# A change to a kernel

A Trainium2 kernel in raw Bass. Each change is traced through the code before it is run; then its result is given, and at the end why.

## The inputs

From the reference program:

~~~python
kernel_name = 'mk_gnn_preln_d4_gnn_r8_bb3ce4'
~~~

The reference program's inputs, by name, type and shape:

~~~text
x: float32 [6250, 64]
src: int32 [206250]
dst: int32 [206250]
edge_type_8: int32 [206250]
edge_weight: float32 [206250]
L0_gnn_W: float32 [64, 64]
L0_gnn_att_src: float32 [4, 16]
L0_gnn_att_dst: float32 [4, 16]
L0_gnn_bias: float32 [64]
L0_gnn_gamma: float32 [64]
L0_gnn_beta: float32 [64]
L1_gnn_weight: float32 [64, 64]
L1_gnn_bias: float32 [64]
L2_gnn_W: float32 [64, 64]
L2_gnn_b: float32 [64]
L3_gnn_basis1: float32 [4, 64, 64]
L3_gnn_comp1: float32 [8, 4]
L3_gnn_root1: float32 [64, 64]
L3_gnn_bias1: float32 [64]
L3_gnn_basis2: float32 [4, 64, 64]
L3_gnn_comp2: float32 [8, 4]
L3_gnn_root2: float32 [64, 64]
L3_gnn_bias2: float32 [64]
~~~

## The kernel

This version passes the check below. Parts that the changes do not touch are left out, as marked.

~~~python
import concourse.bass as bass
from concourse import mybir
from contextlib import ExitStack
NODES = 6250
EDGES = 206250
DIM = 64
HEADS = 4
CH = DIM // HEADS
RELS = 8
BASES = 4
SLOPE = 0.2
EPS = 1e-5
P = 128
WINDOWS = -(-NODES // P)
# ... lines 15 to 17 left out
LASTW = WINDOWS - 1
# ... lines 19 to 31 left out
CPW = WINDOWS + 1
COLV = WINDOWS + 2
GS = (10, 8, 8, 8, 8, 8)
G0 = (0, 10, 18, 26, 34, 42)
NG = len(GS)
assert sum(GS) == CPW
# ... lines 38 to 48 left out
def is_zero(dx):
    return isinstance(dx, int) and dx == 0
def gnn_stack(nc, x, src, dst, etype, eweight, w0, att_src, att_dst, bias0, gamma0, beta0, w1t, b1, w2t, b2,
              basis1, comp1, root1, bias1, basis2, comp2, root2, bias2, out):
    f32, i32, bf16 = mybir.dt.float32, mybir.dt.int32, mybir.dt.bfloat16
    ALU, ACT, AX = mybir.AluOpType, mybir.ActivationFunctionType, mybir.AxisListType
# ... lines 55 to 60 stand in the diff
        def sb(name, shape, dt=f32):
            return ctx.enter_context(nc.sbuf_tensor(name, shape, dt))
        def sem(name):
            return ctx.enter_context(nc.semaphore(name))
        X = sb("X", [P, WINDOWS, DIM])
# ... lines 66 to 69 left out
        Hp = sb("Hp", [P, WINDOWS, TW], bf16)
# ... lines 71 to 78 left out
        csA = sb("csA", [P, WINDOWS * CPW], bf16)
        cdtA = sb("cdtA", [P, WINDOWS * CPW], bf16)
        cdA = sb("cdA", [P, WINDOWS * CPW], bf16)
        ewB = sb("ewB", [P, WINDOWS * CPW])
        csA3, cdtA3, cdA3 = (v[:, :].rearrange("p (w c) -> p w c", w=WINDOWS) for v in (csA, cdtA, cdA))
        typS = Y[:, :, :].rearrange("p w c -> p (w c)")[:, 0:WINDOWS * CPW // 2].bitcast(bf16)
# ... lines 85 to 100 left out
        pidx = sb("pidx", [P, 6])
# ... lines 102 to 125 left out
        class Carve:
            def __init__(self, at=0):
                self.at = at
            def take(self, n, dt=f32):
                size = n * (2 if dt is bf16 else 4)
                size = -(-size // 32) * 32
                a = self.at
                self.at += size
                assert self.at <= ARENA, self.at
                v = arena[:, a // 4:(a + size) // 4]
                if dt is not f32:
                    v = v.bitcast(dt)
                return v[:, 0:n]
# ... lines 139 to 151 left out
        cv = Carve()
# ... lines 153 to 155 left out
        rec_at = cv.at
        rec = cv.take(ECOLS * REC, bf16)
        rec3 = rec.rearrange("p (j f) -> p j f", f=REC)
        raw_at = cv.at
        E = cv.take(NJ * (EW + 3), bf16).rearrange("p (j c) -> p j c", j=NJ)
        cv.at = max(cv.at, raw_at + 3 * 6464)
        small_at = cv.at
# ... lines 163 to 165 left out
        keym, rank, rk, w2c, isd, gd, t37, r2, colv, slot, oe, oscan, zero37, u37 = (cv.take(NJ) for _ in range(14))
# ... lines 167 to 171 left out
        cdS = cv.take(3 * CPW, bf16).rearrange("p (t c) -> p t c", t=3)
        cb = cv.take(CPW, bf16)
        tcode = cv.take(2 * P, bf16)
        rc = Carve(raw_at)
        srcI, dstI, typI = (rc.take(COLS, i32) for _ in range(3))
# ... lines 177 to 183 left out
        fs, fe, fz = (rc.take(4 * WINDOWS)[0:32].rearrange("p (t w) -> p t w", t=4) for _ in range(3))
        f1, f2, f3, f4 = (rc.take(WINDOWS)[0:32] for _ in range(4))
        cnt_junk = rc.take(WINDOWS * CPW, bf16)
        cv = Carve()
        BC = [cv.take(2 * GS[0] * P, bf16) for _ in range(3)]
        OT = [cv.take(2 * GS[0] * P, bf16) for _ in range(3)]
        OD = [cv.take(GS[0] * P, bf16).rearrange("p (k n) -> p k n", n=P) for _ in range(3)]
        W3W = PARTS * (DIM + HEADS)
        W3 = [cv.take(GS[0] * W3W, bf16).rearrange("p (k c) -> p k c", c=W3W) for _ in range(2)]
        WV = DIM + HEADS
        Wf = [cv.take(GS[0] * WV).rearrange("p (k c) -> p k c", c=WV) for _ in range(2)]
        Rf = [cv.take(GS[0] * WV).rearrange("p (k c) -> p k c", c=WV) for _ in range(2)]
        mx = [cv.take(GS[0] * HEADS).rearrange("p (k c) -> p k c", c=HEADS) for _ in range(2)]
        cdw = cv.take(CPW)
# ... lines 198 to 203 left out
        cv = Carve()
        CD = [cv.take(GS[0] * P, bf16).rearrange("p (k n) -> p k n", n=P) for _ in range(3)]
        CS = [cv.take(GS[0] * P, bf16).rearrange("p (k n) -> p k n", n=P) for _ in range(3)]
        AB = [cv.take(GS[0] * P, bf16) for _ in range(3)]
        ccs, ccd = cv.take(CPW), cv.take(CPW)
        c_OM = cv.take(MC * P, bf16).rearrange("p (m n) -> p m n", m=MC)
        c_part = cv.take(WIDE)
        c_Gm = cv.take(MC * DIM).rearrange("p (m c) -> p m c", m=MC)
        c_Rm = cv.take(MC * DIM).rearrange("p (m c) -> p m c", m=MC)
# ... lines 213 to 219 stand in the diff
        RG = [cv.take(GS[0] * RW, bf16).rearrange("p (k c) -> p k c", c=RW) for _ in range(2)]
        r_cdw = cv.take(CPW)
        r_OM = cv.take(MC * 2 * P, bf16).rearrange("p (m n) -> p m n", m=MC)
        r_Gm = cv.take(MC * DIM).rearrange("p (m c) -> p m c", m=MC)
# ... lines 224 to 229 left out
        cv = Carve(2 * HTN)
        qsrc, qdst, qtyp, qew, qrel = (cv.take(COLS) for _ in range(5))
# ... lines 232 to 240 left out
        late_at = cv.at
# ... lines 242 to 248 left out
        qI = [rc.take(COLS, i32) for _ in range(2)]
        s_load, s_edges, s_x, s_xtail = sem("s_load"), sem("s_edges"), sem("s_x"), sem("s_xtail")
        s_dstrow = sem("s_dstrow")
        s_wts, s_wts3, s_wr = sem("s_wts"), sem("s_wts3"), sem("s_wr")
        s_const, s_pool, s_dve = sem("s_const"), sem("s_pool"), sem("s_dve")
        s_var, s_std, s_centered, s_squared = sem("s_var"), sem("s_std"), sem("s_centered"), sem("s_squared")
        s_h, s_h1, s_hrest, s_h2, s_hparts = sem("s_h"), sem("s_h1"), sem("s_hrest"), sem("s_h2"), sem("s_hparts")
        s_w, s_hT, s_hTc, s_y, s_yc = sem("s_w"), sem("s_hT"), sem("s_hTc"), sem("s_y"), sem("s_yc")
        s_stat, s_statT, s_statD, s_statA, s_runs = (sem(n) for n in (
            "s_stat", "s_statT", "s_statD", "s_statA", "s_runs"))
        s_c0, s_c0T, s_keys = sem("s_c0"), sem("s_c0T"), sem("s_keys")
        s_self, s_pself, s_t0, s_th = sem("s_self"), sem("s_pself"), sem("s_t0"), sem("s_th")
        s_held, s_table, s_begin, s_out = sem("s_held"), sem("s_table"), sem("s_begin"), sem("s_out")
        k_step, k_cum, k_pref, k_rank, k_free = (sem(n) for n in ("k_step", "k_cum", "k_pref", "k_rank", "k_free"))
        k_pool, k_ov, k_ovp, k_oe, k_slot = (sem(n) for n in ("k_pool", "k_ov", "k_ovp", "k_oe", "k_slot"))
        k_exp, k_perm, k_code, k_ew, k_cd = (sem(n) for n in ("k_exp", "k_perm", "k_code", "k_ew", "k_cd"))
# ... lines 265 to 277 stand in the diff
        q_gath = [[sem(f"q{n}_gath{s}") for s in range(STOP)] for n in range(6)]
        q_zp, q_zt, q_zc, q_zo = sem("q_zp"), sem("q_zt"), sem("q_zc"), sem("q_zo")
        KINDS = ("attention", "count", "weight", "relation", "relation")
        NN = WINDOWS * NG
# ... lines 282 to 290 left out
        def _(sp):
            sp.dma_start(X[:, 0:LASTW, :],
                         x[0:LASTW * P, :].rearrange("(w p) c -> p w c", p=P)).then_inc(s_x, 16)
            sp.wait_ge(s_xtail, 1)
            sp.dma_start(X[0:TAIL, LASTW, :], x[LASTW * P:NODES, :]).then_inc(s_x, 16)
            sp.dma_start(dstB_i, dst[0:1, :].to_broadcast((P, COLS))).then_inc(s_dstrow, 16)
            sp.dma_start(dstI, dst).then_inc(s_edges, 16)
            sp.dma_start(srcI, src).then_inc(s_edges, 16)
            sp.dma_start(typI, etype).then_inc(s_edges, 16)
            sp.dma_start(ewraw, eweight).then_inc(s_edges, 16)
            for n, v in enumerate((bias0, gamma0, beta0, b1, b2, bias1, bias2)):
                sp.dma_start(rows[:, n, :], v.rearrange("(a c) -> a c", a=1).to_broadcast((P, DIM))).then_inc(s_wts3, 16)
            for n, (b, c, rt) in enumerate(((basis1, comp1, root1), (basis2, comp2, root2))):
                for half in (slice(0, DIM), slice(DIM, P)):
                    sp.dma_start(basis[half, n, :, :], b.rearrange("b i o -> i b o")).then_inc(s_wts3, 16)
                    sp.dma_start(Wr[half, n, RELS, :], rt).then_inc(s_wts3, 16)
                sp.dma_start(comp[:, n, :, :].rearrange("p r b -> p (r b)"),
                             c.rearrange("r b -> (r b)").rearrange("(a c) -> a c", a=1)
                             .to_broadcast((P, RELS * BASES))).then_inc(s_wts3, 16)
            with sp.Fori(0, WINDOWS) as d:
                sp.wait_ge(k_tcode, d + 2)
                sp.dma_start(codes[bass.ds(d, 1)].rearrange("o t c n -> c (o t) n"),
                             tcode[0:CPW, :].rearrange("c (t n) -> c t n", t=2)).then_inc(k_tdma, 16)
            sp.wait_ge(s_t0, 1)
            sp.dma_start(t0.rearrange("(w p) c -> p w c", p=P), Y[:, :, :]).then_inc(s_table, 16)
            sp.wait_ge(s_runs, 1)
            runs = sp.value_load(runs_i[0:1, 0:1], min_val=1, max_val=2)
            sp.wait_ge(k_tdma, 16 * (WINDOWS + 1))
            with sp.If(runs > 1):
                for to, of in ((qrel.bitcast(i32), src), (qI[0], dst), (qI[1], etype), (qew, eweight)):
# ... lines 321 to 347 stand in the diff
            sp.dma_start(out[LASTW * P:NODES, :], X[0:TAIL, LASTW, :]).then_inc(s_load, 16)
            sp.wait_ge(s_load, 32)
            sp.wait_ge(s_table, 16 * 6)
        @block.gpsimd
        def _(pool):
# ... lines 353 to 365 left out
            made = 0
            for n in range(2):
                for b in range(BASES):
                    of_base = basis[:, n, b, :][:, None, :].to_broadcast((P, RELS, DIM))
                    of_relation = comp[:, n, :, b][:, :, None].to_broadcast((P, RELS, DIM))
# ... lines 371 to 373 left out
                    made += 1
                    pool.wait_ge(s_wr, made)
                    if b > 0:
                        pool.tensor_tensor(total, total, term, ALU.add).then_inc(s_wr, 1)
                        made += 1
                        pool.wait_ge(s_wr, made)
            PA, PC = 24, 3
            at = [None, 0]
            def plink(ins, hold=False):
                at[1] += 1
                ins.then_inc(k_pool, 1)
                pool.wait_ge(k_pool, at[0] + at[1])
                if hold:
                    pool.sem_inc(s_held, 1)
            def places(dx, first):
                at[0], at[1] = (0 if first else dx * (PA + PC) - PC), 0
                c = pool.value_load(c0i[0:1, bass.ds(dx, 1)], min_val=0, max_val=COLS - 1)
                plink(pool.tensor_tensor(w2c, w2[:, bass.ds(c, NJ)], pbase[:, 0:1].to_broadcast((P, NJ)), ALU.add))
                plink(pool.tensor_copy(tgc, tg32[:, bass.ds(c, NJ)]), True)
                plink(pool.tensor_scalar(isd, w2c, pbase[:, 1:2], None, ALU.is_equal))
# ... lines 394 to 420 left out
                plink(pool.tensor_scalar(u37, colv, -1.0, float(CPW), ALU.mult, ALU.add))
# ... lines 422 to 424 left out
                assert at[1] == PA
            def untyped_codes(dx, base):
                at[0], at[1] = base, 0
# ... lines 428 to 433 left out
                assert at[1] == PC
            pool.wait_ge(s_keys, 1)
            places(0, True)
            with pool.Fori(1, WINDOWS) as d:
# ... lines 438 to 442 left out
            def gather_all(n, table, width, by, tables, both=False):
                pool.wait_ge(s_table, 16 * tables)
                with pool.Fori(0, WINDOWS) as w:
                    with pool.Fori(0, COLS // STOP) as i:
                        for s in range(STOP):
# ... lines 448 to 452 left out
                            if both:
# ... lines 454 to 468 left out
            def split_few(of, rest, to, v, hi, mid, lo):
                mlink(pool.tensor_copy(to[:, :, hi:hi + v], of))
                mlink(pool.tensor_tensor(rest, of, to[:, :, hi:hi + v], ALU.subtract))
# ... lines 472 to 474 left out
            def lowest(order, dx, g, v):
                n = dx * NG + g
                sz = GS[g]
                pool.wait_ge(f_mid, order * NN + n + 1)
                pool.tensor_tensor(W3[g % 2][:, 0:sz, 2 * v:3 * v], Rf[g % 2][:, 0:sz, 0:v],
                                   W3[g % 2][:, 0:sz, v:2 * v], ALU.subtract).then_inc(f_low, 1)
            def few_bc(a, n):
                return a[:, :, None].to_broadcast((P, MC, n))
            pool.wait_ge(s_table, 16 * 2)
            pool.wait_ge(s_begin, 1)
            with pool.If(runs > 1):
                gather_all(1, t0, WIDE, 0, 2, True)
            with pool.Else():
# ... lines 488 to 490 left out
                for g in range(NG):
# ... lines 492 to 496 left out
                    if g == 4:
                        pool.wait_ge(f_mexp, 1)
                        for h in range(HEADS):
                            mlink(pool.tensor_tensor(
                                Wm[:, :, h * CH:(h + 1) * CH], Gm[:, :, h * CH:(h + 1) * CH],
                                Wm[:, :, DIM + h:DIM + h + 1].to_broadcast((P, MC, CH)), ALU.mult))
                        split_few(Wm, Gm[:, :, 0:WV], W3m, WV, 0, WV, 2 * WV)
                with pool.Fori(1, WINDOWS) as d:
# ... lines 505 to 507 left out
            pool.wait_ge(s_begin, 2)
# ... lines 509 to 516 left out
            pool.wait_ge(s_begin, 3)
# ... lines 518 to 531 left out
            for n in (3, 4):
                pool.wait_ge(s_table, 16 * (n + 2))
                pool.wait_ge(s_begin, n + 1)
# ... lines 535 to 545 left out
        def _(act):
            for n, v in enumerate((att_src, att_dst)):
                act.dma_start(att[:, n, :], v.rearrange("h c -> (h c)").rearrange("(a c) -> a c", a=1)
                              .to_broadcast((P, DIM))).then_inc(s_wts, 16)
# ... lines 550 to 600 left out
            def evict_turned(dx):
                act.wait_ge(k_tr, dx + 2)
                act.wait_ge(k_tdma, dx * 16 + 16)
                act.activation(tcode[0:CPW, :], psb[5][0:CPW, 0:2 * P], ACT.Copy).then_inc(k_tcode, 1)
# ... lines 605 to 624 left out
            def highest(order, dx, g, v):
                n = dx * NG + g
                act.wait_ge(f_whole, 2 * order * NN + n + 3)
                act.wait_ge(f_scat, 2 * order * NN + n + 2)
                act.activation(W3[g % 2][:, 0:GS[g], 0:v], Wf[g % 2][:, 0:GS[g], 0:v], ACT.Copy).then_inc(f_high, 1)
            def middle(order, dx, g, v):
                n = dx * NG + g
                act.wait_ge(f_rest, order * NN + n + 1)
# ... lines 633 to 638 left out
            act.wait_ge(s_begin, 1)
# ... lines 640 to 664 left out
            act.wait_ge(s_begin, 2)
            with act.If(runs < 2):
                with act.Fori(0, WINDOWS) as d:
                    for g in range(NG):
                        n = d * NG + g
                        act.wait_ge(f_gath, n + NN + 4)
                        act.wait_ge(f_scat, n + NN + 1)
# ... lines 672 to 679 left out
            act.wait_ge(s_begin, 3)
# ... lines 681 to 689 left out
            for n in (3, 4):
                o = n - 3
                act.wait_ge(s_begin, n + 1)
                with act.If(runs < 2):
                    def gathered(dx, g):
                        for i in range(GS[g] // 2):
                            q = G0[g] // 2 + i
                            act.wait_ge(r_gath, dx * (CPW // 2) + (o * WINDOWS * (CPW // 2) + q + 1))
                            if i == 0:
                                act.wait_ge(r_scat, dx * NG + (o * NN + g + 1))
                            act.activation(RG[g % 2][:, 2 * i:2 * i + 2, :].rearrange("p k c -> p (k c)"),
                                           ps[q % 2][:, 0:2 * RW], ACT.Copy).then_inc(r_ev, 1)
# ... lines 702 to 713 left out
                    def relate(dx, first, last):
                        for g in range(NG):
                            if g < NG - 1:
                                gathered(dx, g + 1)
                            elif not last:
                                gathered(dx + 1, 0)
                            if not first:
# ... lines 721 to 731 left out
                    with act.Fori(1, LASTW) as d:
# ... lines 733 to 741 left out
        def _(pe):
            def turn(n):
                width = (WIDE, DIM, DIM)[n]
                hT = hT_first if n == 0 else hT_later
                def flips(c):
                    v = n * CHUNKS + c
                    pe.wait_ge(s_hparts, 4 * n + (1 if c < 4 else 2))
# ... lines 749 to 780 left out
            def prefix(dx, j, first):
                pe.wait_ge(k_cum, dx * NJ + j + 1)
                here, i = ring_before(j, 4)
                if here or not first:
# ... lines 785 to 792 left out
            def permute(dx, j):
                pe.wait_ge(k_exp, dx * NJ + j + 1 + NJ)
                if j == 0 and not is_zero(dx):
# ... lines 796 to 802 left out
            def turn_codes(dx):
# ... lines 804 to 806 left out
                pe.transpose(psb[5][0:CPW, 0:P], cdS[:, 0, :], identb[:, :])
                pe.transpose(psb[5][0:CPW, P:2 * P], cdS[:, 2, :], identb[:, :]).then_inc(k_tr, 1)
            def sort_body(dx, first, last):
                for t in range(NJ + LAG):
# ... lines 811 to 816 left out
                    if t == 22 and not first:
# ... lines 818 to 821 left out
            with pe.Fori(1, LASTW) as d:
# ... lines 823 to 843 left out
            def add_all(n, v):
                with pe.Fori(0, WINDOWS) as w:
                    with pe.Fori(0, COLS) as i:
# ... lines 847 to 866 left out
            with pe.If(runs > 1):
                with pe.Fori(0, WINDOWS) as w:
                    with pe.Fori(0, COLS) as i:
# ... lines 870 to 872 left out
                                  start=False, stop=True).then_inc(q_mm, 1)
            pe.sem_inc(f_gath, 3)
            pe.sem_inc(f_scat, 3)
            def gather(order, dx, g, attends):
# ... lines 877 to 883 stand in the diff
                    to = bank_at(g, k)
                    for a in range(PARTS):
                        if c < WINDOWS:
                            rhs = Hp[:, c, a * v:(a + 1) * v]
                        else:
                            rhs = Hp[:, bass.ds(dx, 1), a * v:(a + 1) * v].rearrange("p w c -> p (w c)")
                        last = pe.matmul(to[:, 0:v], OT[g % 3][:, k * P:(k + 1) * P], rhs, start=(a == 0),
                                         stop=(a == PARTS - 1 and not attends))
                    if attends:
                        for a in range(PARTS):
                            last = pe.matmul(to[:, DIM:WIDE], OT[g % 3][:, (sz + k) * P:(sz + k + 1) * P],
                                             tab[:, bass.ds(dx * 24 + a * 8, 8)], start=False, stop=(a == PARTS - 1))
                last.then_inc(f_gath, 1)
            def scatter(order, dx, g, v, used):
# ... lines 898 to 900 left out
                pe.wait_ge(f_low, n + (order * NN + 3))
                pe.wait_ge(f_ohd, n + (2 * order * NN + 1))
# ... lines 903 to 914 left out
            def edge_pass(order, v, used, attends):
                def body(dx, last):
                    for g in range(NG):
                        if g < NG - 2:
                            gather(order, dx, g + 2, attends)
                        elif not last:
                            gather(order, dx + 1, g + 2 - NG, attends)
                        scatter(order, dx, g, v, used)
                gather(order, 0, 0, attends)
                gather(order, 0, 1, attends)
                with pe.Fori(0, LASTW) as d:
                    body(d, False)
                body(LASTW, True)
            pe.wait_ge(s_begin, 1)
# ... lines 929 to 932 left out
            def build(dx, g):
                n = dx * NG + g
                pe.wait_ge(f_ohd, n + (NN + 1))
                pe.wait_ge(f_whole, n + (NN + 1))
# ... lines 937 to 940 left out
                last.then_inc(f_gath, 1)
            def apply(dx, g):
# ... lines 943 to 945 left out
                pe.wait_ge(f_whole, n + (NN + 3))
                if g % 3 == 0:
                    pe.wait_ge(f_accout, dx * 2 + (2 * WINDOWS + h + 1))
                for k in range(GS[g]):
                    c = G0[g] + k
# ... lines 951 to 961 left out
            pe.wait_ge(s_begin, 2)
            with pe.If(runs > 1):
                add_all(2, DIM + 1)
            with pe.Else():
                build(0, 0)
                def count(dx, last):
                    for g in range(NG):
                        if g < NG - 1:
                            build(dx, g + 1)
                        elif not last:
                            build(dx + 1, 0)
                        apply(dx, g)
                with pe.Fori(0, LASTW) as d:
                    count(d, False)
                count(LASTW, True)
            turn(1)
            pe.wait_ge(s_begin, 3)
            with pe.If(runs > 1):
                add_all(3, WIDE)
            with pe.Else():
                edge_pass(1, DIM, 3 * DIM + 8, False)
            turn(2)
            for n in (3, 4):
                o = n - 3
                pe.wait_ge(s_begin, n + 1)
                with pe.If(runs > 1):
                    add_all(n + 1, RELS * DIM)
                with pe.Else():
# ... lines 990 to 996 stand in the diff
                            if not (is_zero(dx) and q < 2 and o == 0):
                                pe.wait_ge(r_ev, pairs + (q if q == 0 else q - 1))
                            for k in (2 * i, 2 * i + 1):
                                c = G0[g] + k
                                rhs = Hp[:, c, 0:RW] if c < WINDOWS else \
                                    Hp[:, bass.ds(dx, 1), 0:RW].rearrange("p w c -> p (w c)")
                                last = pe.matmul(ps[q % 2][:, (k % 2) * RW:(k % 2 + 1) * RW],
                                                 rOT[g % 3][:, k * P:(k + 1) * P], rhs, start=True, stop=True)
                            last.then_inc(r_gath, 1)
                    def scatter_typed(one_hot, rows_of, starts, stops):
                        for b in range(2):
                            for q in range(4):
                                last = pe.matmul(ps[2 + q][:, b * RW:(b + 1) * RW],
                                                 one_hot[32 * q:32 * q + 32, b * P:(b + 1) * P],
# ... lines 1011 to 1013 left out
                    def scatter_rows(dx, g):
                        n6 = dx * NG + g
                        pe.wait_ge(r_ev, dx * (CPW // 2) + (o * WINDOWS * (CPW // 2) + (G0[g] + GS[g]) // 2))
                        pe.wait_ge(r_oh, n6 + (o * NN + 1))
# ... lines 1018 to 1021 left out
                        last.then_inc(r_scat, 1)
                        if g == NG - 1:
# ... lines 1024 to 1027 left out
                            last.then_inc(r_sum, 1)
# ... lines 1029 to 1050 left out
                    def relate(dx, first, last):
                        for g in range(NG):
                            if g < NG - 1:
                                gather_rows(dx, g + 1)
                            elif not last:
                                gather_rows(dx + 1, 0)
                            if not first:
# ... lines 1058 to 1067 left out
                    with pe.Fori(1, LASTW) as d:
# ... lines 1069 to 1074 left out
        def _(dve):
# ... lines 1076 to 1080 left out
            def bc(a, n):
                return a[:, :, None].to_broadcast((*a.shape, n)) if len(a.shape) == 2 else \
                    a[:, :, :, None].to_broadcast((*a.shape, n))
            def along(n, m=WINDOWS):
                return rows[:, n, :][:, None, :].to_broadcast((P, m, DIM))
# ... lines 1086 to 1103 left out
            def split_h():
# ... lines 1105 to 1110 left out
                for h, ws in enumerate(HALVES):
                    dve.wait_ge(s_h2, 2 * n + h + 1)
                    dve.tensor_tensor(Hp[:, ws, 0:DIM], tmp[:, ws, :], Hp[:, ws, 2 * DIM:3 * DIM],
                                      ALU.subtract).then_inc(s_hparts, 1)
# ... lines 1115 to 1151 left out
            link(dve.tensor_copy(pidx[:, 0:1], pidx_i[:, :]))
            link(dve.tensor_scalar(pidx[:, 1:2], pidx[:, 0:1], 1.0, None, ALU.add))
            link(dve.tensor_scalar(pidx[:, 2:3], pidx[:, 0:1], float(P), None, ALU.mult))
            link(dve.tensor_scalar(pidx_i[:, :], pidx_i[:, :], 5, None, ALU.arith_shift_right))
            link(dve.tensor_copy(pidx[:, 4:5], pidx_i[:, :]))
            link(dve.tensor_scalar(pidx[:, 3:4], pidx[:, 4:5], 2.0, None, ALU.mult))
            link(dve.tensor_scalar(winrow[:, :], iota[:, 0:WINDOWS], float(P), None, ALU.mult))
            link(dve.tensor_scalar(before_b[:, :], iota[:, 0:P], pidx[:, 0:1], None, ALU.is_gt))
# ... lines 1160 to 1165 left out
            link(dve.tensor_scalar(w2[:, 0:COLS], dstB, pidx[:, 2:3], 0.0, ALU.is_lt, ALU.add, accum_out=c0f[:, 0:1]))
# ... lines 1167 to 1232 left out
            at = [None, 0]
            def klink(ins):
                at[1] += 1
                ins.then_inc(k_step, 1)
                dve.wait_ge(k_step, at[0] + at[1])
# ... lines 1238 to 1243 left out
            def cumulate(dx, j, first):
# ... lines 1245 to 1249 left out
                if j == 0:
                    dve.tensor_scalar(cum[:, 0, :], iotab[:, 0:KEYS], keym[:, 0:1], None, ALU.is_equal).then_inc(k_cum, 1)
# ... lines 1252 to 1262 left out
            def expand(dx, j):
# ... lines 1264 to 1272 left out
                dve.tensor_scalar(OS[:, j % CRING, :], iotab[:, 0:P], slot[:, j:j + 1], None,
                                  ALU.is_equal).then_inc(k_exp, 1)
            def evict_weights(dx):
                dve.wait_ge(k_code, dx + 1)
                by_field = ps[4][:, 2 * COLV:EW].rearrange("p (f c) -> p c f", f=3)[:, 0:CPW, :]
                dve.tensor_reduce(ewB[:, bass.ds(dx * CPW, CPW)], by_field, AX.X, ALU.add).then_inc(k_ew, 1)
# ... lines 1279 to 1348 left out
            for to, of in ((mrel, m_dst), (msrel, m_src)):
                link(dve.tensor_tensor(m_t, of, m_far, ALU.add))
                link(dve.tensor_tensor(to[:, :, :], m_t[:, None, :].to_broadcast((P, WINDOWS, MC)),
                                       bc(winrow[:, :], MC), ALU.subtract))
            link(dve.tensor_tensor(mtyp8[:, :, :], iota[:, 0:8][:, None, :].to_broadcast((P, MC, 8)), bc(m_typ, 8),
                                   ALU.is_equal))
# ... lines 1355 to 1369 left out
            link(dve.tensor_copy(amax[:, :, :], stA[:, 0:4][:, None, :].to_broadcast((P, WINDOWS, HEADS))))
# ... lines 1371 to 1380 left out
            def highest_scores():
# ... lines 1382 to 1387 left out
                four = ident[:, None, :].to_broadcast((P, HEADS, P))
# ... lines 1389 to 1391 left out
                with dve.Fori(0, WINDOWS) as w:
                    with dve.Fori(0, COLS // STOP) as i:
                        for s in range(STOP):
                            count = index_column(0, w, i, s)
                            dve.tensor_scalar(qSf, iota[:, 0:P], qrel[:, bass.ds(i * STOP + s, 1)], None, ALU.is_equal)
# ... lines 1397 to 1411 left out
            def every_edge(n, kind, v):
                dve.tensor_copy(qrel, qsrc if kind == "count" else qdst)
                settle()
                with dve.Fori(0, WINDOWS) as w:
                    if kind == "relation":
                        dve.memset(qZ, 0.0)
                    with dve.Fori(0, COLS // STOP) as i:
                        for s in range(STOP):
                            col = bass.ds(i * STOP + s, 1)
                            count = index_column(n, w, i, s)
                            dve.tensor_scalar(qS, iotab[:, 0:P], qrel[:, col], None, ALU.is_equal)
                            dve.wait_ge(q_gath[n][s], (w * (COLS // STOP) + i + 1) * (32 if kind == "attention" else 16))
                            if kind == "attention":
# ... lines 1425 to 1434 left out
                            elif kind == "count":
                                dve.tensor_copy(qW[:, 0:DIM], qG[:, 0:DIM])
                                dve.memset(qW[:, DIM:DIM + 1], 1.0)
                            elif kind == "weight":
                                dve.tensor_scalar(qW[:, 0:DIM], qG[:, 0:DIM], qew[:, col], None, ALU.mult)
                                dve.tensor_scalar(qW[:, DIM:WIDE], iota[:, 0:RELS], qtyp[:, col], None, ALU.is_equal)
                            else:
                                dve.tensor_scalar(q8, iota[:, 0:RELS], qtyp[:, col], None, ALU.is_equal)
                                settle()
                                dve.tensor_tensor(qW.rearrange("p (r c) -> p r c", r=RELS),
                                                  qG[:, 0:DIM][:, None, :].to_broadcast((P, RELS, DIM)),
# ... lines 1446 to 1457 left out
                            if kind == "relation":
# ... lines 1459 to 1465 left out
                    if kind == "relation":
# ... lines 1467 to 1519 left out
            link(dve.tensor_copy(agg[:, :, DIM:WV], pself))
            link(dve.tensor_tensor(X[:, :, :], X[:, :, :], along(2), ALU.add))
            dve.sem_inc(s_begin, 1)
            def flink(ins):
# ... lines 1524 to 1542 stand in the diff
                def one_hots(dx, g):
                    if g == 0:
                        flink(dve.tensor_copy(cdw, cdA3[:, bass.ds(dx, 1), :].rearrange("p w c -> p (w c)")))
                    dve.wait_ge(f_scat, dx * NG + (2 * order * NN + g + 1))
                    for k in range(GS[g]):
                        last = dve.tensor_scalar(OD[g % 3][:, k, :], iotab1[:, 0:P], cdw[:, G0[g] + k:G0[g] + k + 1], None,
                                                 ALU.is_equal)
                    last.then_inc(f_ohd, 1)
                def scores(dx, g):
                    dve.wait_ge(f_gath, dx * NG + (2 * order * NN + g + 4))
# ... lines 1553 to 1558 left out
                def weigh(dx, g):
                    n = dx * NG + (order * NN + g)
                    m = GS[g] // 2
                    if attends:
# ... lines 1563 to 1569 left out
                    else:
                        dve.wait_ge(f_gath, dx * NG + (2 * order * NN + g + 4))
                        for h in range(2):
                            ks = slice(h * m, (h + 1) * m)
                            w = ewB[:, bass.ds(dx * CPW + (G0[g] + h * m), m)]
# ... lines 1575 to 1577 left out
                def rest(dx, g):
                    n = dx * NG + (order * NN + g)
                    sz = GS[g]
                    dve.wait_ge(f_high, n + 1)
                    if counts:
                        t = typS[:, bass.ds(dx * CPW + G0[g], sz)]
                        dve.tensor_tensor(W3[g % 2][:, 0:sz, 3 * DIM:3 * DIM + RELS],
                                          iotab[:, 0:RELS][:, None, :].to_broadcast((P, sz, RELS)), bc(t, RELS),
                                          ALU.is_equal)
# ... lines 1587 to 1589 left out
                def evict(dx, h):
                    if h == 0:
                        dve.wait_ge(f_scat, dx * NG + (2 * order * NN + 3 + 3))
# ... lines 1593 to 1603 left out
                def few(dx):
                    for m in range(MC):
                        last = dve.tensor_scalar(OM[:, m, :], iotab[:, 0:P],
                                                 mrel[:, bass.ds(dx, 1), m:m + 1].rearrange("p w c -> p (w c)"), None,
                                                 ALU.is_equal)
                    last.then_inc(f_ohm, 1)
# ... lines 1610 to 1619 stand in the diff
                                scores(dx, g + 1)
                            one_hots(dx, g + 1)
                        elif not last:
                            if attends:
                                scores(dx + 1, 0)
                            one_hots(dx + 1, 0)
                        if g == 2 and not first:
                            evict(dx - 1, 1)
                        if g == 3:
                            few(dx)
                            if attends and first:
                                dve.wait_ge(f_mmx, 1)
                                dve.tensor_tensor(Dm[:, :, 0:HEADS], Dm[:, :, 0:HEADS], Dm[:, :, HEADS:8],
                                                  ALU.max).then_inc(f_mmx, 1)
# ... lines 1634 to 1642 stand in the diff
                body(0, True, False)
                with dve.Fori(1, LASTW) as d:
                    at[0], at[1] = d * S + (ofs + 1 - h_links), 0
                    body(d, False, False)
                at[0], at[1] = LASTW * S + (ofs + 1 - h_links), 0
                body(LASTW, False, True)
# ... lines 1649 to 1652 left out
            with dve.If(runs > 1):
                every_edge(1, "attention", WV)
            with dve.Else():
                dve.sem_inc(f_oht, 3)
# ... lines 1657 to 1662 stand in the diff
            link(dve.tensor_tensor(Hn[:, :, :], Hn[:, :, :], tmp[:, :, :], ALU.add))
            center(Hn[:, :, :])
            link(dve.tensor_tensor(tmp[:, :, :], tmp[:, :, :], bch(st[:, 2, :]), ALU.mult))
            link(dve.tensor_tensor(tmp[:, :, :], tmp[:, :, :], along(1), ALU.mult))
# ... lines 1667 to 1673 left out
            dve.sem_inc(s_begin, 1)
            def count_pass(ofs):
                def codes_of(dx):
                    flink(dve.tensor_copy(ccs[:, 0:WINDOWS], csA3[:, :, bass.ds(dx, 1)].rearrange("p w c -> p (w c)")))
                    flink(dve.tensor_copy(ccs[:, WINDOWS:CPW], csA3[:, bass.ds(dx, 1), WINDOWS:CPW].rearrange("p w c -> p (w c)")))
                    flink(dve.tensor_copy(ccd[:, 0:WINDOWS], cdA3[:, :, bass.ds(dx, 1)].rearrange("p w c -> p (w c)")))
                    flink(dve.tensor_copy(ccd[:, WINDOWS:CPW], cdA3[:, bass.ds(dx, 1), WINDOWS:CPW].rearrange("p w c -> p (w c)")))
                def one_hots(dx, g):
                    dve.wait_ge(f_gath, dx * NG + (NN + g + 1))
                    for k in range(GS[g]):
                        dve.tensor_scalar(CD[g % 3][:, k, :], iotab1[:, 0:P], ccd[:, G0[g] + k:G0[g] + k + 1], None,
                                          ALU.is_equal)
                        last = dve.tensor_scalar(CS[g % 3][:, k, :], iotab1[:, 0:P], ccs[:, G0[g] + k:G0[g] + k + 1], None,
                                                 ALU.is_equal)
                    last.then_inc(f_ohd, 1)
                def evict(dx, h):
                    if h == 0:
                        dve.wait_ge(f_scat, dx * NG + (NN + 3 + 3))
# ... lines 1692 to 1701 left out
                def few(dx):
                    for m in range(MC):
                        last = dve.tensor_scalar(c_OM[:, m, :], iotab[:, 0:P],
                                                 msrel[:, bass.ds(dx, 1), m:m + 1].rearrange("p w c -> p (w c)"), None,
                                                 ALU.is_equal)
                    last.then_inc(f_ohm, 1)
                def body(dx, first):
                    codes_of(dx)
                    for g in range(NG):
                        one_hots(dx, g)
                        if g == 2 and not first:
                            evict(dx - 1, 1)
                        if g == 3:
                            few(dx)
                        if g == 5:
                            evict(dx, 0)
                at[0], at[1] = ofs, 0
                body(0, True)
                with dve.Fori(1, WINDOWS) as d:
                    at[0], at[1] = d * 10 + (ofs - 3), 0
                    body(d, False)
                at[0], at[1] = ofs + 10 * WINDOWS - 3, 0
# ... lines 1724 to 1742 left out
            link(dve.tensor_scalar(typS, cdtA[:, :], float(P), pidx[:, 3:4], ALU.is_gt, ALU.add))
            link(dve.tensor_tensor(X[:, :, :], X[:, :, :], along(4), ALU.add))
            dve.sem_inc(s_begin, 1)
# ... lines 1746 to 1758 left out
            def relation_pass(o, ofs):
                def one_hots(dx, g):
                    if g == 0:
                        if not is_zero(dx):
                            dve.wait_ge(r_oh, dx * NG + o * NN)
                        flink(dve.tensor_copy(r_cdw, cdtA3[:, bass.ds(dx, 1), :].rearrange("p w c -> p (w c)")))
                    dve.wait_ge(r_scat, dx * NG + (o * NN + g + 1))
                    for k in range(GS[g]):
                        last = dve.tensor_scalar(RO[g % 2][:, k, :], iotab1[:, :], r_cdw[:, G0[g] + k:G0[g] + k + 1], None,
                                                 ALU.is_equal)
                    last.then_inc(r_oh, 1)
                def take_sums(dx):
                    dve.wait_ge(r_sum, dx + (o * WINDOWS + 1))
# ... lines 1772 to 1786 left out
                def few(dx):
                    for m in range(MC):
                        for b, bit in enumerate((m_b0, m_b1)):
                            last = dve.tensor_scalar(r_OM[:, m, b * P:(b + 1) * P], iotab[:, 0:P],
                                                     mrel[:, bass.ds(dx, 1), m:m + 1].rearrange("p w c -> p (w c)"),
                                                     bit[:, m:m + 1], ALU.is_equal, ALU.mult)
                    last.then_inc(f_ohm, 1)
                def body(dx, first, last):
# ... lines 1795 to 1804 stand in the diff
                            one_hots(dx + 1, 0)
                        if g == 1 and not first:
                            rest_of_sums(dx - 1)
                        if g == 3:
                            few(dx)
# ... lines 1810 to 1817 stand in the diff
                with dve.Fori(1, LASTW) as d:
                    at[0], at[1] = d * 2 + ofs, 0
                    body(d, False, False)
                at[0], at[1] = LASTW * 2 + ofs, 0
                body(LASTW, False, True)
# ... lines 1823 to 1828 left out
            link(dve.tensor_tensor(X[:, :, :], X[:, :, :], along(6), ALU.add))
            for n in (3, 4):
                dve.sem_inc(s_begin, 1)
                with dve.If(runs > 1):
# ... lines 1833 to 1839 stand in the diff
                if n == 3:
                    dve.wait_ge(s_table, 16 * 5)
                    link(dve.tensor_tensor(tmp[:, :, :], wide, along(5), ALU.add))
                    for ws in HALVES:
# ... lines 1844 to 1852 left out
def kernel(**inputs):
# ... lines 1854 to 1863 left out
    for name in _INS:
# ... lines 1865 to 1875 left out
        args.append(nc.dram_tensor(f"in_{name}", a.shape, _mybir.dt.from_np(a.dtype), kind="ExternalInput").ap())
    args.append(nc.dram_tensor("out_x", (NODES, DIM), _mybir.dt.float32, kind="ExternalOutput").ap())
# ... lines 1878 to 1880 left out
~~~

## The check

Each version is built for the chip and then run in the instruction-level simulator with its race detector on. The run must end, and the outputs must be finite and agree with the reference within bounds. A version can fail by a data race, a semaphore race, a deadlock, NaN or inf, wrong values, a read of memory that it has not written, or a refusal by the build. The simulator fills memory that was never written with NaN and refuses most reads of bytes that still belong to an earlier tile.

## Change 1, to the kernel above

~~~diff
--- before.py
+++ after.py
@@ -55,6 +55,7 @@
     t0 = nc.dram_tensor("rows_l0", (ROWS, WIDE), f32, kind="Internal").ap()
     td = nc.dram_tensor("rows_dst", (ROWS, 8), f32, kind="Internal").ap()
     th = [None] + [nc.dram_tensor(f"rows_h{n}", (ROWS, DIM), f32, kind="Internal").ap() for n in range(1, 5)]
+    hots = nc.dram_tensor("hots", (WINDOWS, P, CPW * P), bf16, kind="Internal").ap()
     codes = nc.dram_tensor("codes", (WINDOWS, 2, CPW, P), bf16, kind="Internal").ap()
     ctx = ExitStack()
     with ctx:
@@ -213,7 +214,6 @@
         CW = PARTS * DIM + 1
         c_W3m = cv.take(MC * CW, bf16).rearrange("p (m c) -> p m c", m=MC)
         cv = Carve()
-        rBC = [cv.take(GS[0] * P, bf16) for _ in range(3)]
         rOT = [cv.take(GS[0] * P, bf16) for _ in range(3)]
         RO = [cv.take(GS[0] * 2 * P, bf16).rearrange("p (k n) -> p k n", n=2 * P) for _ in range(2)]
         RW = PARTS * DIM
@@ -265,13 +265,15 @@
         k_tr, k_tcode, k_tdma = sem("k_tr"), sem("k_tcode"), sem("k_tdma")
         k_fl, k_flp, k_oc, k_mi = sem("k_fl"), sem("k_flp"), sem("k_oc"), sem("k_mi")
         f_bc = [sem(f"f_bc{a}") for a in range(3)]
+        f_kept = [sem(f"f_kept{a}") for a in range(3)]
+        f_hot = [sem(f"f_hot{a}") for a in range(3)]
         f_oht, f_ohd, f_gath, f_whole, f_high, f_rest, f_mid, f_low = (sem(n) for n in (
             "f_oht", "f_ohd", "f_gath", "f_whole", "f_high", "f_rest", "f_mid", "f_low"))
         f_mx, f_exp, f_scat, f_sum, f_accout, f_ohm, f_step = (sem(n) for n in (
             "f_mx", "f_exp", "f_scat", "f_sum", "f_accout", "f_ohm", "f_step"))
         f_mg, f_mstep, f_mmx, f_mexp, f_misc = (sem(n) for n in ("f_mg", "f_mstep", "f_mmx", "f_mexp", "f_misc"))
-        r_oht, r_oh, r_gath, r_ev, r_scat, r_sum = (sem(n) for n in (
-            "r_oht", "r_oh", "r_gath", "r_ev", "r_scat", "r_sum"))
+        r_oh, r_gath, r_ev, r_scat, r_sum = (sem(n) for n in (
+            "r_oh", "r_gath", "r_ev", "r_scat", "r_sum"))
         z_free, z_s, z_hi, z_rest, z_mid, z_low, z_t, z_tc, z_out, z_done = (sem(n) for n in (
             "z_free", "z_s", "z_hi", "z_rest", "z_mid", "z_low", "z_t", "z_tc", "z_out", "z_done"))
         q_load, q_idx, q_in, q_mm, q_ei, q_eo = (sem(n) for n in ("q_load", "q_idx", "q_in", "q_mm", "q_ei", "q_eo"))
@@ -321,27 +323,56 @@
                     sp.dma_start(to, of).then_inc(q_load, 16)
             sp.wait_ge(s_t0, 2)
             sp.dma_start(td.rearrange("(w p) c -> p w c", p=P), dtab[:, :, :]).then_inc(s_table, 16)
-            def load_codes(order, both, at):
-                sp.wait_ge(s_begin, at + 1)
-                with sp.Fori(0, WINDOWS) as d:
+            def hots_of(dx, g):
+                return hots[bass.ds(dx, 1), :, G0[g] * P:(G0[g] + GS[g]) * P].rearrange("o p n -> (o p) n")
+            def keep(dx, g):
+                sp.dma_start(hots_of(dx, g), OT[g % 3][:, 0:GS[g] * P]).then_inc(f_kept[g % 3], 16)
+            def load_codes():
+                sp.wait_ge(s_begin, 1)
+                def body(dx, first):
                     for g in range(NG):
-                        n = d * NG + g
-                        made = f_oht if order < 2 else r_oht
-                        sp.wait_ge(made, (order % 2) * NN + n + 1)
-                        to = (BC if order < 2 else rBC)[g % 3]
-                        of = codes[bass.ds(d, 1), 0:2 if both else 1, G0[g]:G0[g] + GS[g], :]
-                        m = (2 if both else 1) * GS[g] * P
-                        sp.dma_start(to[:, 0:m].rearrange("p (t c) -> p t c", t=2 if both else 1),
+                        sp.wait_ge(f_oht, dx * NG + g + 1)
+                        of = codes[bass.ds(dx, 1), 0:2, G0[g]:G0[g] + GS[g], :]
+                        sp.dma_start(BC[g % 3][:, 0:2 * GS[g] * P].rearrange("p (t c) -> p t c", t=2),
                                      of.rearrange("o t k n -> o t (k n)")
-                                     .to_broadcast((P, 2 if both else 1, GS[g] * P))).then_inc(f_bc[g % 3], 16)
+                                     .to_broadcast((P, 2, GS[g] * P))).then_inc(f_bc[g % 3], 16)
+                        if g >= 3:
+                            keep(dx, g - 3)
+                        elif not first:
+                            keep(dx - 1, g + 3)
+                body(0, True)
+                with sp.Fori(1, WINDOWS) as d:
+                    body(d, False)
+                for g in range(3, NG):
+                    sp.wait_ge(f_oht, LASTW * NG + g + 4)
+                    keep(LASTW, g)
+                for a in range(3):
+                    sp.wait_ge(f_kept[a], 16 * 2 * WINDOWS)
+            def load_hots(order):
+                sp.wait_ge(s_begin, order + 2)
+                o = order - 2
+                def body(dx, first):
+                    for g in range(NG):
+                        if order == 1:
+                            sp.wait_ge(f_gath, dx * NG + (2 * NN + g + 1))
+                        elif g >= 3:
+                            sp.wait_ge(r_gath, dx * (CPW // 2) + (o * WINDOWS * (CPW // 2) + G0[g - 2] // 2))
+                        elif not first:
+                            sp.wait_ge(r_gath, dx * (CPW // 2) + (o * WINDOWS * (CPW // 2)
+                                                                  + (G0[g + 3] + GS[g + 3] - CPW) // 2))
+                        to = (OT if order == 1 else rOT)[g % 3]
+                        sp.dma_start(to[:, 0:GS[g] * P], hots_of(dx, g)).then_inc(f_hot[g % 3], 16)
+                body(0, True)
+                with sp.Fori(1, WINDOWS) as d:
+                    body(d, False)
             with sp.If(runs < 2):
-                load_codes(0, True, 0)
+                load_codes()
             for n in range(1, 5):
                 sp.wait_ge(s_th, n)
                 sp.dma_start(th[n].rearrange("(w p) c -> p w c", p=P), Hn[:, :, :]).then_inc(s_table, 16)
                 if n > 1:
                     with sp.If(runs < 2):
-                        load_codes(n - 1, False, n)
+                        load_hots(n - 1)
             sp.wait_ge(s_out, 1)
             sp.dma_start(out[0:LASTW * P, :].rearrange("(w p) c -> p w c", p=P),
                          X[:, 0:LASTW, :]).then_inc(s_load, 16)
@@ -877,7 +908,10 @@
                 n = dx * NG + g
                 v = WIDE if attends else DIM
                 sz = GS[g]
-                pe.wait_ge(f_oht, n + (order * NN + 4))
+                if attends:
+                    pe.wait_ge(f_oht, n + 4)
+                else:
+                    pe.wait_ge(f_hot[g % 3], dx * 32 + (g // 3 + 1) * 16)
                 pe.wait_ge(f_whole, n + (2 * order * NN + 1))
                 for k in range(sz):
                     c = G0[g] + k
@@ -990,7 +1024,7 @@
                     if o == 0:
                         pe.sem_inc(r_scat, 2)
                     def gather_rows(dx, g):
-                        pe.wait_ge(r_oht, dx * NG + (o * NN + g + 4))
+                        pe.wait_ge(f_hot[g % 3], dx * 32 + ((o + 1) * 2 * WINDOWS + g // 3 + 1) * 16)
                         for i in range(GS[g] // 2):
                             q = G0[g] // 2 + i
                             pairs = dx * (CPW // 2) + o * WINDOWS * (CPW // 2)
@@ -1524,19 +1558,14 @@
                 at[1] += 1
                 ins.then_inc(f_step, 1)
                 dve.wait_ge(f_step, at[0] + at[1])
-            def turned_one_hots(dx, g, order, both, one_hot, of):
-                made = f_oht if order < 2 else r_oht
-                dve.wait_ge(f_bc[g % 3], dx * 32 + (order * 2 * WINDOWS + g // 3 + 1) * 16)
-                m = (2 if both else 1) * GS[g] * P
-                if order < 2:
-                    dve.wait_ge(f_gath, dx * NG + (2 * order * NN + g + 1))
-                elif g >= 3:
-                    dve.wait_ge(r_gath, dx * (CPW // 2) + ((order - 2) * WINDOWS * (CPW // 2) + G0[g - 2] // 2))
-                elif order > 2 or not is_zero(dx):
-                    dve.wait_ge(r_gath, dx * (CPW // 2) + ((order - 2) * WINDOWS * (CPW // 2)
-                                                           + (G0[g + 3] + GS[g + 3] - CPW) // 2))
-                dve.tensor_scalar(one_hot[g % 3][:, 0:m], of[g % 3][:, 0:m], pidx[:, 1:2], None,
-                                  ALU.is_equal).then_inc(made, 1)
+            def turned_one_hots(dx, g):
+                dve.wait_ge(f_bc[g % 3], dx * 32 + (g // 3 + 1) * 16)
+                if g >= 3 or not is_zero(dx):
+                    dve.wait_ge(f_kept[g % 3], dx * 32 + g // 3 * 16)
+                dve.wait_ge(f_gath, dx * NG + g + 1)
+                m = 2 * GS[g] * P
+                dve.tensor_scalar(OT[g % 3][:, 0:m], BC[g % 3][:, 0:m], pidx[:, 1:2], None,
+                                  ALU.is_equal).then_inc(f_oht, 1)
             def edge_pass(order, ofs, v, h_links, attends):
                 S = 2 * h_links + 1
                 counts = not attends
@@ -1610,10 +1639,10 @@
                 def body(dx, first, last):
                     for g in range(NG):
                         weigh(dx, g)
-                        if g < NG - 3:
-                            turned_one_hots(dx, g + 3, order, attends, OT, BC)
-                        elif not last:
-                            turned_one_hots(dx + 1, g + 3 - NG, order, attends, OT, BC)
+                        if attends and g < NG - 3:
+                            turned_one_hots(dx, g + 3)
+                        elif attends and not last:
+                            turned_one_hots(dx + 1, g + 3 - NG)
                         rest(dx, g)
                         if g < NG - 1:
                             if attends:
@@ -1634,9 +1663,9 @@
                         if g == 5:
                             evict(dx, 0)
                 at[0], at[1] = ofs, 0
-                for g in range(3):
-                    turned_one_hots(0, g, order, attends, OT, BC)
                 if attends:
+                    for g in range(3):
+                        turned_one_hots(0, g)
                     scores(0, 0)
                 one_hots(0, 0)
                 at[0], at[1] = ofs + 1, 0
@@ -1657,6 +1686,8 @@
                 dve.sem_inc(f_whole, 2)
                 dve.sem_inc(f_accout, 2)
                 edge_pass(0, OFS[0], WV, 2, True)
+                for a in range(3):
+                    dve.wait_ge(f_kept[a], 16 * 2 * WINDOWS)
             link(dve.reciprocal(ns[:, 0, :, :], agg[:, :, DIM:WV]))
             t4d = tmp[:, :, :].rearrange("p w (h c) -> p w h c", h=HEADS)
             link(dve.tensor_tensor(t4d, w4d, bc(ns[:, 0, :, :], CH), ALU.mult))
@@ -1795,10 +1826,6 @@
                     for g in range(NG):
                         if g == 0 and not first:
                             take_sums(dx - 1)
-                        if g < NG - 3:
-                            turned_one_hots(dx, g + 3, 2 + o, False, rOT, rBC)
-                        elif not last:
-                            turned_one_hots(dx + 1, g + 3 - NG, 2 + o, False, rOT, rBC)
                         if g < NG - 1:
                             one_hots(dx, g + 1)
                         elif not last:
@@ -1810,8 +1837,6 @@
                         if g == 5 and not first:
                             take_out(dx - 1)
                 at[0], at[1] = ofs, 0
-                for g in range(3):
-                    turned_one_hots(0, g, 2 + o, False, rOT, rBC)
                 one_hots(0, 0)
                 at[0], at[1] = ofs + 1, 0
                 body(0, True, False)
@@ -1833,7 +1858,6 @@
                     every_edge(n + 1, "relation", RELS * DIM)
                 with dve.Else():
                     if n == 3:
-                        dve.sem_inc(r_oht, 3)
                         dve.sem_inc(z_free, 1)
                         dve.sem_inc(z_done, 1)
                     relation_pass(n - 3, OFS[n])
~~~

### Trace

1. The hunks, in order.
 - DRAM: `hots`, (49, 128, 6400) bf16, is added.
 - Arena: `rBC` goes, so `rOT`, `RO`, `RG` and what follows in that carve move down 3·2560 = 7680 bytes.
 - Semaphores: `f_kept[3]` and `f_hot[3]` are added, `r_oht` is removed.
 - SP: `load_codes` now serves pass 0 only and also stores `OT` to `hots`. `load_hots` fills `OT` (order 1) or `rOT` (orders 2, 3).
 - PE: `gather` and `gather_rows` wait on `f_hot`.
 - DVE: `turned_one_hots` runs in pass 0 only, with a `f_kept` wait. A final `f_kept` wait follows pass 0. The relation calls and `sem_inc(r_oht, 3)` go.

2. Constants. WINDOWS = 49, CPW = 50, NG = 6, NN = 294, LASTW = 48. Group ends are 10, 18, 26, 34, 42, 50. Let n = 6·dx + g.

3. Does pass 0 store the right tile? `dve.sem_inc(f_oht, 3)` precedes the pass, so one-hot n leaves `f_oht` at n+4. SP waits for n+1, which means one-hot n−3 is complete, and then reloads `BC` and issues keep n−3. For g = 3, 4, 5 that is `keep(dx, g - 3)`. For g = 0, 1, 2 it is `keep(dx - 1, g + 3)`, and slots agree modulo 3. At dx = 0, g = 0..2 there is no keep. At the end g = 3, 4, 5 of window 48 wait for 288+g+4, exactly their own one-hots. All 294 groups are stored once, at columns G0·128 to (G0+GS)·128. The source `OT[...][:, 0:GS[g]*P]` is the t = 0 half, the half that the old later passes built from `codes` t = 0 with the same `pidx[:, 1:2]`.

4. Can DVE overwrite `OT` while SP stores it? One-hot (dx, g) waits for `f_kept[g % 3]` at dx·32 + (g//3)·16. Earlier keeps of that slot number 2·dx + g//3. (0,3) needs 16; (1,0) needs 32; (48,5) needs 1552, which is 97 keeps. Only dx = 0, g < 3 skips the wait, with no earlier keep. The PE reader is covered by `f_gath` at n+1: preset 3 plus gathers through n−3. Closed for both readers.

5. Can two stores share one semaphore in flight, the hazard the Trainium skill's DMA page gives? Keep n+3 needs one-hot n+3, and that waited for the full count of keep n. They never overlap. `f_bc` is serial likewise: load n+3 follows one-hot n, which waited for load n.

6. Is there a cycle? One-hot n needs keep n−3, which SP issues after `BC` n. That needs only one-hot n−3. Gather n needs one-hot n, and one-hot n+3 needs gather n. Each of these chains leads from one-hot n back to one-hot n−3, and the final keeps need only the last one-hots. No cycle.

7. Who orders the DRAM read after the write? SP itself waits for `f_kept[a]` at 16·98 = 1568 on all three slots before leaving `load_codes`, and every `load_hots` comes later on SP. The stores are complete, not merely issued. DVE waits for the same 1568 before moving on, so a later use of the `OT` bytes gated by `s_begin` follows the stores' reads.

8. Order 1. `load_hots(1)` waits for `s_begin` 3, the same gate as the old `load_codes(1, False, 2)`. It then waits for `f_gath` at 588+n+1. Preset 3, 294 gathers and 294 builds make 591, and gather n−3 brings 588+n+1. So n = 0, 1, 2 pass on the preset, and (0,3) waits for gather 0. PE waits for `f_hot[g % 3]` at 32·dx + 16·(g//3+1): 16 at (0,0), 32 at (0,3), 1568 at (48,5). Reload n+3 follows gather n, which saw load n whole, so counts cannot mix.

9. Did PE lose an ordering when `f_oht` vanished here? Its PSUM bank is guarded by `f_whole` at n + 589. With 2 preset and 588 earlier groups this is group n−2, later than the weigh n−3 that the old one-hot implied. The `Wf` and `W3` waits (`f_high`, `f_scat`, `f_low`) stay. The first DMA into `OT` follows DVE's increment of `s_begin`, itself after a linked add. Lines 1746 to 1758, after that increment, are left out; nothing printed there touches `OT`.

10. Orders 2 and 3. Loads wait for `s_begin` 4 and 5. For g = 3, `r_gath` must reach 25·dx + G0[1]/2 = +5, the five pairs of group 0; for g = 5, +13. For g = 0 of a later window, (34−50)//2 = −8 gives 25·dx − 8 = 25·(dx−1) + 17, the end of old group 3. All correct; order 3 adds 1225.

11. Order 3 drops the old `r_gath` wait for its first three groups, as `first` skips it. Is `rOT` still being read then? DVE gives `s_begin` 5 only after relation pass 0, whose last sums need `r_sum` for window 48. That comes from PE matmuls after all gathers, and the Trainium skill's TensorE page states that MATMULs complete in program order. `s_begin` 5 therefore covers them.

12. `gather_rows` waits for 32·dx + ((o+1)·98 + g//3 + 1)·16. For o = 0 at (0,0): 99·16 = 1584, one load beyond order 1's 1568. For o = 1: 197·16 = 3152, one beyond 3136. At (48,5) of o = 1: 1536 + 198·16 = 4704 = 3·1568. Exact.

13. Does the arena shift expose a live buffer? `rOT` now occupies 0 to 7680, just where SP wrote `rBC` after the same `s_begin` 4. `RO` runs from 7680 to 17920 and `RG` from 17920. DVE and ACT write them after `s_begin` 4, once order 1's readers of `OT` (15360 to 30720) have fed the finished sums. The total shrinks.

14. Removed DVE waits in the relation pass guarded `rOT` and `rBC` only. `RO` keeps `r_scat`; `RG` keeps `r_scat` on ACT. No printed user of `r_oht` remains, and `turned_one_hots` increments no `flink` step, so the step offsets hold.

15. Legality. `hots_of` merges a size-1 dim with p (steps 819200 and 6400), a valid merge. SBUF sides keep 128 partitions in dim 0, dtypes match, and SP-issued plain copies need no cast. Five more semaphores net; the full count depends on the unprinted STOP.

16. The riskiest access is the store of `OT` against the next one-hot in that slot, closed by `dve.wait_ge(f_kept[g % 3], dx * 32 + g // 3 * 16)`. The DRAM reuse is closed by SP's 1568 waits. No fault was met, so the forecast is a pass, with residual doubt only about left-out lines.

Verdict before the run: it passes the check (chance of passing: 88 in 100).

### Result

The version failed with a data race.

~~~text
RaceCondition: Single-core race (core 0)
READ(Hp) without proper synchronization with prior op WRITE(Hp) which is DVE instruction #23464, but this READ is only synchronized with DVE instructions through #23463.
Prior Instruction I-14945 : DVE TensorTensor wait:S[s_h2]>=13 out=[dt.bfloat16@Hp_set:[[10584, 128], [216, 28], [1, 64]]] in=[dt.float32@tmp_set:[[3136, 128], [1, 1792]], dt.bfloat16@Hp_set+128:[[10584, 128], [216, 28], [1, 64]]] op=AluOpType.subtract  update:S[s_hparts]++1
Current Instruction I-8534 :  PE Matmult wait:S[r_ev]>=1225 out=[dt.float32@PS_set:[[4096, 128], [1, 192]]] in=[dt.bfloat16@Hp_set:[[10584, 128], [1, 192]], dt.bfloat16@arena_set:[[32768, 128], [1, 128]]] start_tensor_calc=True stop_tensor_calc=True tile_size=(128, 128) tile_position=(0, 0) 
~~~

## Trying a fix

The DVE subtract, waiting for `s_h2` at 13 (2*6 + 0 + 1), writes the low part of `Hp` for relation pass `o = 1`. PE's matmul waits for `r_ev` at 1225, the first pair of that pass, and is ordered only through DVE #23463, one short. Formerly `gather_rows` waited for `r_oht`, raised by a DVE instruction after the split. The change replaced it with `f_hot`, fed by SP's load after `s_begin` 5; the bare `dve.sem_inc(s_begin, 1)` does not await the subtracts. The repair is to order both halves before PE's reads. Each split adds two to `s_hparts`, so splits 5 and 6 end at 12 and 14, which is 2*n + 6. PE is the printed reader, so the wait goes there. Order 1 and `n == 3` have linked X adds before `s_begin`, likely after their splits.

~~~diff
--- before.py
+++ after.py
@@ -1019,4 +1019,5 @@
                 o = n - 3
                 pe.wait_ge(s_begin, n + 1)
+                pe.wait_ge(s_hparts, 2 * n + 6)
                 with pe.If(runs > 1):
                     add_all(n + 1, RELS * DIM)
~~~

At `n == 4` the count of 14 covers both final subtracts, hence the middle parts that they awaited through `s_h2`. At `n == 3` the count is 12. No later increment can race: split 6 follows relation pass 0, which needs PE past its wait. The risk is a left-out call that changes the count, giving a deadlock, or another ordering that `r_oht` carried; `turn`'s counts and the message's 13 support the arithmetic. Chance of passing: 88 in 100.

The patched version passed the check.

The pass confirms that waiting at `n == 4` for 14 on `s_hparts` ends the race; it was not run on a chip. The patch cures the fault and keeps `hots`. The 12 at `n == 3` was not tested alone; that a linked add already covers it is a guess at left-out lines. Standing before the `If`, the wait also holds PE in the `runs > 1` branch. A DVE wait before `dve.sem_inc(s_begin, 1)` would serve too.

## Why change 1 failed

A signal vouches only for work that its raiser has completed or waited for. `r_oht` was raised on completion by a `tensor_scalar` that DVE issued after the split, so it vouched for `Hp` as well as for `rOT`. The SP load behind `f_hot` reads only `hots`, and the scatter's `r_oh` wait comes after the first gathers.

The Trainium skill's PSUM page says that a sequencer increment waits for dispatch of the earlier instructions, not for their completion. A chip therefore has no ordering here either and could read stale or half-written `Hp`.

The trace in hindsight. Step 14 was too narrow: "Removed DVE waits in the relation pass guarded `rOT` and `rBC` only." That holds for the waits the removed block performed, but the step never asked what PE inherited from waiting on its increment. Step 9 asked whether PE lost an ordering, but for order 1 only, and never tested the operand `rhs = Hp[...]`. Steps 11 and 12 proved `rOT` and the `f_hot` counts, which stand, without asking who wrote `Hp`. Step 16 named the wrong access as the riskiest, the store of `OT`, and its forecast of a pass was false.

The printed code pointed to it: `split_h` raises `s_hparts`, and the only PE wait on it printed before the repair is in `flips`, at most 4·2+2 = 10 for `turn(2)`. `s_begin` 4 is preceded by a printed `link(...)` with `along(6)`; `s_begin` 5 has no such printed link just before it. The end of the `n == 3` block, lines 1844 to 1852, is left out, so only the message shows that nothing there waited for the split. The patched version adds the missing wait in PE and leaves the slot, `BC` and keep counts as the trace found them.

To carry over. When a change removes a wait or moves it to another semaphore, list every operand that the waiting instruction and those after it read or write, and find what now orders the earlier conflicting accesses to each. A bare `sem_inc` after an unawaited write does not.
